# A change to a kernel

A Trainium2 kernel in Tile. Each change is traced through the code before it is run; then its result is given, and at the end why.

## The inputs

From the reference program:

~~~python
kernel_name = 'mk_gnn_resnorm_d1_gnn_r8_859a8e'
_drawn_inputs = setup_inputs
def setup_inputs(seed: int=0):
    np.random.seed(seed)
    _w = jnp.asarray
    def _rec_inputs():
        import jax
        import jax.numpy as jnp
        _gk = jax.random.key(seed)
        x = -0.0003713 + 1 * jax.random.normal(jax.random.fold_in(_gk, 1), (12500, 128), jnp.float32)
        src = jax.random.randint(jax.random.fold_in(_gk, 2), (200000,), 0, 12500, jnp.int32)
        dst = jax.random.randint(jax.random.fold_in(_gk, 3), (200000,), 0, 12500, jnp.int32)
        _o = jnp.argsort(dst, stable=True)
        src = src[_o]
        dst = dst[_o]
        edge_type_8 = jax.random.randint(jax.random.fold_in(_gk, 12), (200000,), 0, 8, jnp.int32)
        return (x, src, dst, edge_type_8)
    x, src, dst, edge_type_8 = _rec_inputs()
    def _L0_gnn_setup():
        import jax, jax.numpy as jnp
        import numpy as np
        N_NODES = 12500
        N_EDGES = 200000
        HIDDEN = 128
        N_REL = 8
        N_BASES = 8
        N_LAYERS = 2
        def _rgcn_conv(x, src, dst, et, basis, comp, root, bias):
            W = jnp.einsum('rb,bio->rio', comp, basis)
            xw = jnp.einsum('ni,rio->nro', x, W)
            msgs = xw[src, et]
            seg = dst * N_REL + et
            summed = jax.ops.segment_sum(msgs, seg, num_segments=N_NODES * N_REL)
            cnt = jax.ops.segment_sum(jnp.ones((msgs.shape[0],), x.dtype), seg, num_segments=N_NODES * N_REL)
            mean = summed / jnp.maximum(cnt, 1.0)[:, None]
            agg = mean.reshape(N_NODES, N_REL, HIDDEN).sum(axis=1)
            return agg + x @ root + bias
        key = jax.random.key(seed)
        ks = jax.random.split(key, 8)
        x = jax.random.normal(ks[0], (N_NODES, HIDDEN), dtype=jnp.float32)
        edge_index = jax.random.randint(ks[1], (2, N_EDGES), 0, N_NODES, dtype=jnp.int64)
        edge_type = jax.random.randint(ks[2], (N_EDGES,), 0, N_REL, dtype=jnp.int64)
        s = 1.0 / np.sqrt(HIDDEN)
        basis = jax.random.normal(ks[3], (N_LAYERS, N_BASES, HIDDEN, HIDDEN), dtype=jnp.float32) * s
        comp = jax.random.normal(ks[4], (N_LAYERS, N_REL, N_BASES), dtype=jnp.float32) * (1.0 / np.sqrt(N_BASES))
        root = jax.random.normal(ks[5], (N_LAYERS, HIDDEN, HIDDEN), dtype=jnp.float32) * s
        bias = jnp.zeros((N_LAYERS, HIDDEN), dtype=jnp.float32)
        return {'x': x, 'edge_index': edge_index, 'edge_type': edge_type, 'basis': basis, 'comp': comp, 'root': root, 'bias': bias}
    _L0_gnn_all = _L0_gnn_setup()
    _L0_gnn_in = {k: v for k, v in _L0_gnn_all.items() if k in ('basis', 'comp', 'root', 'bias')}
    del _L0_gnn_all
    return {'x': x, 'src': src, 'dst': dst, 'edge_type_8': edge_type_8, 'L0_gnn_basis': _L0_gnn_in['basis'], 'L0_gnn_comp': _L0_gnn_in['comp'], 'L0_gnn_root': _L0_gnn_in['root'], 'L0_gnn_bias': _L0_gnn_in['bias']}
def setup_inputs(seed=0):
    import zlib
    import numpy as np
    out = dict(_drawn_inputs(seed))
    spreads = {'L0_gnn_bias': (0.0, 0.1)}
    factors = {}
    for name, (base, spread) in spreads.items():
        noise = np.random.default_rng([zlib.crc32(name.encode()), seed]).standard_normal(out[name].shape)
        drawn = base * np.exp(spread * noise) if base else spread * noise
        out[name] = jnp.asarray(drawn.astype(out[name].dtype))
    for name, factor in factors.items():
        out[name] = (out[name] * factor).astype(out[name].dtype)
    return out
~~~

## The kernel

This version passes the check below. Parts that the changes do not touch are left out, as marked.

~~~python
from contextlib import ExitStack
import concourse.bass as bass
import concourse.tile as tile
from concourse import mybir
from concourse.masks import make_identity
from concourse._compat import with_exitstack
F32 = mybir.dt.float32
F16 = mybir.dt.float16
I32 = mybir.dt.int32
AF = mybir.ActivationFunctionType
ALU = mybir.AluOpType
AX = mybir.AxisListType
PSUM = bass.MemoryType.PSUM
DRAM = bass.MemoryType.DRAM
# ... lines 15 to 28 left out
):
    nc = tc.nc
    P = 128
    N, D = x.shape
    E = src.shape[0]
    L, NB = basis.shape[0], basis.shape[1]
    R = comp.shape[1]
    NT = (N + P - 1) // P
    G = 4
    NACC = 2
    T = -(-E // (P * G)) * G
    NG = T // G
# ... lines 41 to 45 left out
    const = ctx.enter_context(tc.tile_pool(name="g_const", bufs=1))
    dram = ctx.enter_context(tc.tile_pool(name="g_dram", bufs=1, space=DRAM))
    src_i = const.tile([P, T], I32, name="src_i")
    key_f = const.tile([P, T], F32, name="key_f")
# ... lines 50 to 52 left out
    with tc.tile_pool(name="g_edges", bufs=1) as ep:
# ... lines 54 to 65 left out
        nc.vector.scalar_tensor_tensor(key_f, fa, float(R), etf, op0=ALU.mult, op1=ALU.add)
# ... lines 67 to 72 left out
        nc.vector.scalar_tensor_tensor(hk_f, fb, float(R), etf, op0=ALU.mult, op1=ALU.add)
    ident = const.tile([P, P], F32, name="ident")
# ... lines 75 to 88 left out
    eps = const.tile([P, 1], F32, name="eps")
# ... lines 90 to 99 left out
    w_sb = const.tile([P, L, R + 1, D], F32, name="w_sb")
    bias_sb = const.tile([P, L, D], F32, name="bias_sb")
# ... lines 102 to 105 left out
    def weights():
        with tc.tile_pool(name="g_wload", bufs=1) as wp:
# ... lines 108 to 112 left out
            for l in range(L):
                b_sb = wp.tile([P, NB, D], F32, name="b_sb")
# ... lines 115 to 124 left out
        NF = N // P
        half = NF // 2
# ... lines 127 to 130 left out
    def edges(l, table, cnt):
        AHEAD = 3
        with ExitStack() as es:
            gp = es.enter_context(tc.tile_pool(name=f"g_gp{l}", bufs=AHEAD + 2))
            wk = es.enter_context(tc.tile_pool(name=f"g_wk{l}", bufs=2))
# ... lines 136 to 147 left out
            for g in range(NG):
# ... lines 149 to 153 left out
                same = wk.tile([P, G, P], F32, name="same", bufs=3)
                nc.vector.tensor_tensor(same, pk, key_f[:, ts].unsqueeze(2).to_broadcast([P, G, P]),
                                        op=ALU.is_equal)
                if l == 0:
# ... lines 158 to 171 left out
                    half = NT * R // 2
# ... lines 173 to 194 left out
    def nodes(l, h_sb):
        last = l == L - 1
        with ExitStack() as es:
            sp = es.enter_context(tc.tile_pool(name=f"g_sp{l}", bufs=2))
            wk = es.enter_context(tc.tile_pool(name=f"g_nw{l}", bufs=2))
            pt_p = es.enter_context(tc.tile_pool(name=f"g_pt{l}", bufs=2, space=PSUM))
            po_p = es.enter_context(tc.tile_pool(name=f"g_po{l}", bufs=2, space=PSUM))
            for nt in range(NT):
# ... lines 203 to 215 left out
                for r0 in range(0, R + 1, 4):
                    r1 = min(r0 + 4, R + 1)
                    pt = pt_p.tile([P, 4, P], F32, name=f"pt{r0}", bufs=2)
# ... lines 219 to 226 left out
                po = po_p.tile([P, D], F32, name="po")
# ... lines 228 to 239 left out
                st = wk.tile([P, nc.vector.BN_STATS_DIM], F32, name="st")
# ... lines 241 to 249 left out
    with tc.tile_pool(name="g_cntp", bufs=1, space=PSUM) as cp:
        cnt = cp.tile([P, 2, 512], F32, name="cnt")
        with tc.tile_pool(name="g_zp", bufs=1) as zp:
# ... lines 253 to 258 left out
        half = NT * R // 2
# ... lines 260 to 265 left out
class Plan:
    def __init__(self, tc, lanes):
# ... lines 268 to 271 left out
        for kind, n in lanes.items():
            for i in range(n):
                self.sems[kind, i] = tc.alloc_semaphore(f"s_{kind}{i}")
# ... lines 275 to 280 left out
    def add(self, eng, emit, reads=(), writes=(), lane=None, n=1):
        raw, war = {}, {}
        writes = list(writes) + [c for c in reads if c[0] in self.banks]
        def need(d, op):
            proc, at = self.ops[op][0:2]
# ... lines 286 to 314 left out
        for d, exact in ((raw, True), (war, False)):
            for p, at in d.items():
                if known.get(p, 0) >= at or waits.get(p, 0) >= at:
                    continue
                if p in self.signals and not exact:
                    later = [a for a in self.signals[p] if a >= at]
                    at = min(later) if later else at
                waits[p] = max(at, waits.get(p, 0))
# ... lines 323 to 327 left out
        for p, at in waits.items():
# ... lines 329 to 334 left out
        at = self.count[proc]
# ... lines 336 to 338 left out
        self.ops.append((proc, at, eng, emit, waits))
    seen = None
    last = None
    banks = ("ps", "py", "po", "pt", "ct")
    def emit(self):
        value = {e: {a: i + 1 for i, a in enumerate(sorted(s))} for e, s in self.signals.items()}
        for proc, at, eng, emit, waits in self.ops:
            for p, a in sorted(waits.items(), key=str):
                self.engines[eng].wait_ge(self.sems[p], value[p][a] if p in value else a)
            ins = emit()
            if proc != eng:
                for x in ins if isinstance(ins, list) else [ins]:
                    x.then_inc(self.sems[proc], 16)
            elif at in value[eng]:
                ins.then_inc(self.sems[eng], 1)
        for p in self.last:
            self.engines["SP"].wait_ge(self.sems[p], self.count[p])
# ... lines 356 to 362 stand in the diff
        return self.tiles[i], (self.name, i)
@with_exitstack
def ordered_path(
    ctx: ExitStack,
    tc: tile.TileContext,
    bad: bass.AP,
    x: bass.AP,
    src: bass.AP,
    dst: bass.AP,
    et: bass.AP,
    basis: bass.AP,
    comp: bass.AP,
    root: bass.AP,
    bias: bass.AP,
    out: bass.AP,
):
    nc = tc.nc
    P = 128
    N, D = x.shape
    E = src.shape[0]
    L, NB = basis.shape[0], basis.shape[1]
    R = comp.shape[1]
    NT = (N + P - 1) // P
    K = P // R
    T = -(-E // P)
    LAST = E - (T - 1) * P
    B = -(-T // P)
    BF = T // P
    TL = T - BF * P
    Q = 4
    NQ = -(-T // Q)
    G = 8
    NG = -(-T // G)
    GB = P // G
    HALO = 48
    C = P + 2 * HALO
# ... lines 399 to 412 stand in the diff
    kr = keep([P, B * P], F32, "kr")
    w = keep([P, B * P], F32, "w")
# ... lines 415 to 422 stand in the diff
    id_h = keep([P, P], F16, "id_h")
# ... lines 424 to 434 stand in the diff
    small = {n: keep([P, 1], t, n) for n, t in (
        ("nb_i", I32), ("nb_n", F32), ("p_in", I32), ("p_inf", F32), ("p_g", I32), ("p_gf", F32),
# ... lines 437 to 462 stand in the diff
    v1 = keep([P, P], F32, "v1")
    v2 = keep([P, P], F32, "v2")
    v3 = keep([P, P], F32, "v3")
    real = keep([P, B], F32, "real")
    part_f = keep([P, 1], F32, "part_f")
    span = keep([P, B], F32, "span")
    lsp = keep([P, 2], F32, "lsp")
    own = keep([P, B, GB], F32, "own")
    off = keep([P, B], F32, "off")
    o2 = keep([P, B], F32, "o2")
    nb_f = keep([1, 1], F32, "nb_f")
    plan = Plan(tc, {"hw": 8, "aq": 4, "gq": 3})
    plan.seen, plan.last = {}, {}
    def vec(emit, reads=(), writes=()):
        plan.add("DVE", emit, reads, writes)
    def act(emit, reads=(), writes=()):
        plan.add("ACT", emit, reads, writes)
    def pe(emit, reads=(), writes=()):
        plan.add("PE", emit, reads, writes)
    def pool(emit, reads=(), writes=()):
        plan.add("POOL", emit, reads, writes)
    def load(out_t, in_t, reads=(), writes=(), q="SP"):
        e = nc.sync if q == "SP" else nc.scalar
        plan.add(q, lambda: e.dma_start(out_t, in_t), reads, writes, lane="hw" if q == "SP" else "aq")
    def copy(out_t, in_t, reads, writes):
        act(lambda: nc.scalar.activation(out_t, in_t, AF.Copy), reads, writes)
    rows_g = {}
    def gather(l, q):
        if q >= NQ:
            return
        t, cell = rows_r.take()
        rows_g[l, q] = (t, cell)
        ids = idx if l == 0 else idy
        def emit():
            return [nc.gpsimd.indirect_dma_start(
                out=t[:, i - q * Q, :], out_offset=None, in_=x if l == 0 else y_d,
                in_offset=bass.IndirectOffsetOnAxis(ap=ids[:, i:i + 1], axis=0))
                for i in range(q * Q, min((q + 1) * Q, T))]
# ... lines 501 to 507 stand in the diff
        def emit0():
            return nc.vector.tensor_scalar(w_sb[:, l, r, :], b_sb[:, l, 0, :], comp_sb[:, c0:c0 + 1], None,
                                           op0=ALU.mult)
        vec(emit0, [("b_sb", l), "comp"], [("w", l, r)])
        for b in range(1, NB):
            vec(lambda b=b: nc.vector.scalar_tensor_tensor(
                w_sb[:, l, r, :], b_sb[:, l, b, :], comp_sb[:, c0 + b:c0 + b + 1], w_sb[:, l, r, :],
                op0=ALU.mult, op1=ALU.add), [], [("w", l, r)])
    def rows(a, t0, n, c0, c1):
        return bass.AP(tensor=a.tensor, offset=a.offset + t0 * P + c0, ap=[[P, n], [1, c1 - c0]])
    def blocks(a, b0, b1, c0, c1):
        return bass.AP(tensor=a.tensor, offset=a.offset + b0 * P * P + c0,
                       ap=[[P, P], [P * P, b1 - b0], [1, c1 - c0]])
# ... lines 521 to 531 left out
    def start():
# ... lines 533 to 542 left out
        vec(lambda: nc.vector.memset(src_i[:, BF, :], 0), [], [("pad", "src")])
        vec(lambda: nc.vector.memset(ex[:, BF, :], R), [], [("pad", "ex")])
        vec(lambda: nc.vector.tensor_scalar(ident, jmp, 0.0, None, op0=ALU.is_equal), ["jmp"], ["ident"])
        for q, a, t, nm in (("ACT", dst, dx, "dx"), ("SP", et, ex, "ex")):
            load(t[0:1, 0, HALO:], rows(a, 0, 1, 0, P + HALO), [], [(nm, 0, 1)], q)
            load(t[1:113, 0, :], rows(a, 1, 112, -HALO, P + HALO), [], [(nm, 0, 2)], q)
            load(t[113:P, 0, :], rows(a, 113, P - 113, -HALO, P + HALO), [], [(nm, 0, 3)], q)
        load(src_i[:, 1:BF, :], blocks(src, 1, BF, 0, P), [], [("src", b) for b in range(1, BF)])
        load(src_i[:TL - 1, BF, :], rows(src, BF * P, TL - 1, 0, P), [("pad", "src")], [("src", BF)])
        load(src_i[TL - 1:TL, BF, :LAST], rows(src, T - 1, 1, 0, LAST), [("pad", "src")], [("src", BF, 1)])
        load(comp_sb, bass.AP(tensor=comp.tensor, offset=comp.offset, ap=[[0, P], [1, L * R * NB]]), [],
             ["comp"], "ACT")
        load(b_sb[:, 0], basis[0].rearrange("b i o -> i b o"), [], [("b_sb", 0)])
# ... lines 556 to 563 stand in the diff
    def turned(by, dst_t, name, src_t, src_c, b0, b1, skip=0):
        pt, pc = pt_b
        nb = b1 - b0
        def emit():
            for b in range(nb):
                last = nc.tensor.transpose(pt[:, b, :], src_t[:, b, :], ident)
            return last
        pe(emit, [src_c, "ident"], [pc])
        o = dst_t[:, b0 * P + skip:b1 * P]
        i = pt[:, :nb, :].rearrange("p b t -> p (b t)")[:, skip:]
        cells = [(name, b) for b in range(b0, b1)]
# ... lines 575 to 580 left out
        vec(lambda: nc.vector.tensor_copy(t[:, :b1 - b0, :], src_i[:, b0:b1, :]), ends("src", b0, b1), [c])
        turned("DVE", idx, "idx", t, c, b0, b1, Q if b0 == 0 else 0)
    def counts(i):
# ... lines 584 to 586 left out
        dxc = ends("dx", b0, b1) + ([("dx", 0, n) for n in (1, 2, 3)] if b0 == 0 else [])
# ... lines 588 to 592 left out
        vec(lambda: nc.vector.tensor_single_scalar(low[:, :nb], dx[:, bs], 255, op=ALU.bitwise_and), dxc, ["low"])
# ... lines 594 to 596 left out
        for s0 in range(1, HALO, S4):
            ss = range(s0, min(s0 + S4, HALO))
            eq, ec = eqs.take()
# ... lines 600 to 603 left out
            def emit(ss=ss, eq=eq, s0=s0):
                for s in ss:
                    nc.tensor.matmul(ct[:, :nb, :], id_h, eq[:, s - s0, :nb, main], start=(s == 1), stop=False)
                    last = nc.tensor.matmul(ct[:, :nb, :], id_h, eq[:, s - s0, :nb, HALO - s:HALO + P - s],
                                            start=False, stop=(s == HALO - 1))
                return last
            pe(emit, [ec + (s - s0,) for s in ss] + ["id_h"], [cc])
            yield
        rel, rc = turns.take()
# ... lines 613 to 635 left out
        pt, pc = pt_b
        def emit():
            for b in range(nb):
                last = nc.tensor.transpose(pt[:, b, :], nr[:, b, :], ident)
            return last
# ... lines 641 to 644 left out
    def where():
        dxc = ends("dx", 0, B) + [("dx", 0, n) for n in (1, 2, 3)] + [("pad", "dx")]
# ... lines 647 to 658 left out
        pt, pc = pt_b
        pf = pt.rearrange("p b t -> p (b t)")[:, :B * GB]
        pe(lambda: nc.tensor.matmul(pf, sel.rearrange("p g k -> p (g k)"), spread.rearrange("p b g -> p (b g)"),
                                    start=True, stop=True), ["sel", "spread"], [pc])
        for b in range(B):
            vec(lambda b=b: nc.vector.tensor_scalar(base[:, b], iota_f[:, :GB].rearrange("p (a c) -> p a c", c=2),
                                                    64.0, float(b * P * GB // 2 - P), op0=ALU.mult, op1=ALU.add),
                ["iota"], [("base", b)])
        bc = [("base", b) for b in range(B)]
        vec(lambda: nc.vector.tensor_scalar(base[:, :, :, 1], base[:, :, :, 1], 64.0, None, op0=ALU.add), bc, ["base"])
        vec(lambda: nc.vector.tensor_tensor(pos.rearrange("p b g -> p (b g)"), pf,
                                            base.rearrange("p b a c -> p (b a c)"), op=ALU.subtract),
            [pc, "base"] + bc, ["pos"])
        vec(lambda: nc.vector.tensor_scalar(pos, pos, small["p_rf"], None, op0=ALU.add), ["p_rf"], ["pos"])
    def check_edges(b):
        dxc = [("dx", b), ("dx", b, 1), ("dx", b, 2), ("dx", b, 3), ("pad", "dx")]
        for emit, r, wr in (
            (lambda: nc.vector.tensor_tensor(v1, dx[:, b, HALO + 1:HALO + P + 1], dx[:, b, main], op=ALU.is_lt),
             dxc, "v1"),
            (lambda: nc.vector.tensor_tensor(v2, dx[:, b, 2 * HALO:2 * HALO + P], dx[:, b, main], op=ALU.subtract),
             dxc, "v2"),
            (lambda: nc.vector.tensor_scalar(v3, v2, 250.0, None, op0=ALU.is_gt), ["v2"], "v3"),
            (lambda: nc.vector.tensor_tensor(v1, v1, v3, op=ALU.max), ["v3"], "v1"),
            (lambda: nc.vector.tensor_scalar(v3, v2, 1.0, None, op0=ALU.is_lt), ["v2"], "v3"),
            (lambda: nc.vector.tensor_tensor(v1, v1, v3, op=ALU.max), ["v3"], "v1"),
            (lambda: nc.vector.tensor_reduce(fails[:, b:b + 1], v1, axis=AX.X, op=ALU.max), ["v1"], ("fails", b)),
        ):
            vec(emit, r, [wr])
    def check_span():
        dxc = ends("dx", 0, B) + [("dx", 0, n) for n in (1, 2, 3)] + [("pad", "dx")]
        for emit, r, wr in (
            (lambda: nc.vector.tensor_copy(part_f, part), ["part"], "part_f"),
            (lambda: nc.vector.memset(real, 1.0), [], "real"),
            (lambda: nc.vector.tensor_scalar(real[:, BF:B], part_f, float(TL - 1), None, op0=ALU.is_lt),
             ["part_f"], "real"),
            (lambda: nc.vector.tensor_tensor(span, dx[:, :, HALO + P - 1], dx[:, :, HALO], op=ALU.subtract),
             dxc, "span"),
            (lambda: nc.vector.tensor_scalar(span, span, float(K - 1), None, op0=ALU.is_gt), [], "span"),
            (lambda: nc.vector.tensor_tensor(span, span, real, op=ALU.mult), ["real"], "span"),
            (lambda: nc.vector.tensor_reduce(fails[:, B:B + 1], span, axis=AX.X, op=ALU.max), ["span"], ("fails", B)),
            (lambda: nc.vector.tensor_tensor(lsp[:, 0:1], dx[:, BF, HALO + LAST - 1:HALO + LAST],
# ... lines 700 to 707 left out
    def check_place():
        for emit, r, wr in (
            (lambda: nc.vector.tensor_scalar(real[:, BF:B], part_f, float(TL), None, op0=ALU.is_lt),
             ["part_f"], "real"),
            (lambda: nc.vector.tensor_tensor(own, base.rearrange("p b a c -> p b (a c)"),
                                             mine[:, None, :].to_broadcast([P, B, GB]), op=ALU.mult),
             ["base", "mine"], "own"),
# ... lines 715 to 722 left out
        ):
            vec(emit, r, [wr])
    def check_all():
        pt, pc = pt_b
        pb = pt.rearrange("p b t -> p (b t)")
        pe(lambda: nc.tensor.matmul(pb[0:1, :B + 3], ones, fails, start=True, stop=True),
           ["ones"] + [("fails", b) for b in range(B + 3)], [pc])
        vec(lambda: nc.vector.tensor_reduce(nb_f, pb[0:1, :B + 3], axis=AX.X, op=ALU.max), [pc], ["nb_f"])
        vec(lambda: nc.vector.tensor_copy(bad, nb_f), ["nb_f"], ["bad"])
    def rows_of(j):
        return min(P, N - j * P)
    def tiles_of(g):
# ... lines 735 to 741 stand in the diff
        t, cell = dm_r.take()
        dms[l, q] = (t, cell)
        wide, ids = (P, kr) if l == 0 else (2 * P, near)
        def emit():
            for i in range(q * Q, q * Q + in_quad(q)):
                last = nc.vector.tensor_scalar(t[:, i - q * Q, :wide], cols[:, :wide], ids[:, i:i + 1],
                                               w[:, i:i + 1], op0=ALU.is_equal, op1=ALU.mult)
# ... lines 749 to 776 stand in the diff
        s, sc = s_b[q % 2]
        def emit():
            for i in range(in_quad(q)):
                last = nc.tensor.matmul(s[:, i, :], t[:, i, :], d[:, i, :P], start=True, stop=True)
            return last
        pe(emit, [c, dc], [sc])
        g = q * Q // G
        if g not in sT:
            sT[g] = sT_r.take()
        o, oc = sT[g]
        k0 = q * Q - g * G
# ... lines 788 to 795 stand in the diff
        t, c = sT.pop(g)
        y, yc = y_b
        def emit():
            for r in range(R):
                last = nc.tensor.matmul(y[:m], t[:, r, :nt, :].rearrange("p t k -> p (t k)"), w_sb[:, 0, r, :],
                                        start=(r == 0), stop=(r == R - 1))
            return last
        pe(emit, [c + (0,), c + (1,)] + [("w", 0, r) for r in range(R)], [yc])
        o, oc = ys[g] = ys_r.take()
        copy(o[:m], y[:m], [yc], [oc])
    def place_in(g):
        m = tiles_of(g) * K
        t, c = pl[g] = pl_r.take()
        vec(lambda: nc.vector.tensor_scalar(t[:m], cols[:m], pos[:m, g // (2 * R), g % (2 * R):g % (2 * R) + 1],
                                            None, op0=ALU.is_equal), ["cols", "pos"], [c])
    def place(g):
# ... lines 812 to 863 stand in the diff
        a, ac = acc[k]
        n = in_quad(q)
# ... lines 866 to 916 stand in the diff
        for _ in range(n):
            if next(gen, gen) is gen:
                return True
        return False
    start()
    sources(0, 1)
    vec(lambda: nc.vector.tensor_copy(id_h, ident), ["ident"], ["id_h"])
    vec(lambda: nc.vector.memset(eps, 1e-5), [], ["eps"])
    vec(lambda: nc.vector.memset(ones, 1.0), [], ["ones"])
    vec(lambda: nc.vector.tensor_single_scalar(small["nb_i"], part, G, op=ALU.add), ["part"], ["nb_i"])
    vec(lambda: nc.vector.tensor_single_scalar(small["nb_i"], small["nb_i"], 4, op=ALU.logical_shift_right), [], ["nb_i"])
    vec(lambda: nc.vector.tensor_copy(small["nb_n"], small["nb_i"]), ["nb_i"], ["nb_n"])
    vec(lambda: nc.vector.tensor_scalar(small["nb_n"], small["nb_n"], float(P), float(-P), op0=ALU.mult, op1=ALU.add),
        [], ["nb_n"])
# ... lines 931 to 941 stand in the diff
        weight(0, r)
    def prep():
        for i in range(1, len(groups)):
            if i + 1 < len(groups):
                sources(*groups[i + 1])
                yield
            yield from counts(i)
    parts = prep()
# ... lines 950 to 956 stand in the diff
        if q == 1:
            where()
        if q % 2 == 0 and g > 0:
            place_in(g - 1)
# ... lines 961 to 977 stand in the diff
            weight(1, q)
        if parts is not None:
            if run(parts, 2):
                parts = None
# ... lines 982 to 1021 stand in the diff
def kernel_body(
    ctx: ExitStack,
    tc: tile.TileContext,
    x: bass.AP,
    src: bass.AP,
    dst: bass.AP,
    et: bass.AP,
    basis: bass.AP,
    comp: bass.AP,
    root: bass.AP,
    bias: bass.AP,
    out: bass.AP,
# ... lines 1034 to 1043 left out
def kernel(**inputs):
# ... lines 1045 to 1051 left out
    for name in _INS:
        a = _np.ascontiguousarray(inputs[name])
        arrays[f"in_{name}_dram"] = a
        args.append(nc.dram_tensor(f"in_{name}_dram", a.shape, _mybir.dt.from_np(a.dtype), kind="ExternalInput").ap())
    for i, (shape, dtype) in enumerate(_OUTS):
        dt = _mybir.dt.from_np(_np.dtype(dtype))
        args.append(nc.dram_tensor(f"out_{i}_dram", shape, dt, kind="ExternalOutput").ap())
# ... lines 1059 to 1063 left out
~~~

## The check

Each version is built for the chip and then run in the instruction-level simulator with its race detector on. The run must end, and the outputs must be finite and agree with the reference within bounds. A version can fail by a data race, a semaphore race, a deadlock, NaN or inf, wrong values, a read of memory that it has not written, or a refusal by the build. The simulator fills memory that was never written with NaN and refuses most reads of bytes that still belong to an earlier tile. Tile gives a tile its slot at its first write; tiles of one tag take their slots in the order in which the code first writes them, while other ready work may be reordered; a deadlock over slots is found when the kernel is built.

## Change 1, to the kernel above

~~~diff
--- before.py
+++ after.py
@@ -356,7 +356,7 @@
 class Ring:
     def __init__(self, pool, n, shape, dtype, name):
         self.name, self.at = name, 0
-        self.tiles = [pool.tile(shape, dtype, name=f"{name}{i}") for i in range(n)]
+        self.tiles = n if pool is None else [pool.tile(shape, dtype, name=f"{name}{i}") for i in range(n)]
     def take(self):
         i = self.at
         self.at = (i + 1) % len(self.tiles)
@@ -399,14 +399,17 @@
     S4 = 4
     AHEAD = 12
     H = R // 2
-    assert D == P and R * K == P and B == BF + 1 and 1 < TL and LAST < P and BF % 4 == 0
+    S = 8
+    GN = P * S
+    NX = -(-N // GN)
+    HA = 8
+    assert D == P and R * K == P and B == BF + 1 and 1 < TL and LAST < P and BF % 4 == 0 and NQ % 2 == 1 and N % 2 == 0
     main = slice(HALO, HALO + P)
     const = ctx.enter_context(tc.tile_pool(name="const", bufs=1))
     dram = ctx.enter_context(tc.tile_pool(name="dram", bufs=1, space=DRAM))
     psum = ctx.enter_context(tc.tile_pool(name="psum", bufs=1, space=PSUM))
     def keep(shape, dtype, name):
         return const.tile(shape, dtype, name=name)
-    hT_d = dram.tile([NT * P, P], F32, name="hT_d")
     y_d = dram.tile([N * R, D], F32, name="y_d")
     idx = keep([P, B * P], I32, "idx")
     idy = keep([P, B * P], I32, "idy")
@@ -415,8 +418,7 @@
     near = keep([P, B * P], F32, "near")
     pos = keep([P, B, 2 * R], F32, "pos")
     w_sb = keep([P, L, R + 1, D], F32, "w_sb")
-    bias_sb = keep([P, D], F32, "bias_sb")
-    bias_t = keep([P, 1], F32, "bias_t")
+    bias_t = keep([P, L], F32, "bias_t")
     eps = keep([P, 1], F32, "eps")
     ones = keep([P, 1], F32, "ones")
     ident = keep([P, P], F32, "ident")
@@ -424,11 +426,35 @@
     jmp = keep([P, P], I32, "jmp")
     iota_f = keep([P, 2 * P], F32, "iota_f")
     part = keep([P, 1], I32, "part")
-    dx = keep([P, B, C], I32, "dx")
-    ex = keep([P, B, C], I32, "ex")
-    src_i = keep([P, B, P], I32, "src_i")
+    over = {}
+    at = HA * P
+    def early(n, dtype, name, cells):
+        nonlocal at
+        over[name] = (at, at + n, cells)
+        at += n
+        return lambda arena: arena[:, over[name][0]:over[name][1]].bitcast(dtype)
+    tu_f = [early(4 * P, F32, f"tu{i}", [("tu", i)] + [("tu", i, b) for b in range(4)]) for i in range(3)]
+    eq_f = [early(S4 * 4 * C // 2, F16, f"eq{i}", [("eq", i, s) for s in range(S4)]) for i in range(2)]
+    low_f = early(4 * C, I32, "low", ["low"])
+    key_f = early(4 * C // 2, F16, "key", ["key"])
+    b_f = early(L * NB * D, F32, "b_sb", [("b_sb", l) for l in range(L)])
+    src_f = early(B * P, I32, "src_i", [("src", b) for b in range(B)] + [("src", BF, 1), ("pad", "src")])
+    dx_f = early(B * C, I32, "dx", [("dx", b) for b in range(B)] + [("dx", 0, n) for n in (1, 2, 3)]
+                 + [("dx", BF, 1), ("pad", "dx")])
+    ex_f = early(B * C, I32, "ex", [("ex", b) for b in range(B)] + [("ex", 0, n) for n in (1, 2, 3)]
+                 + [("ex", BF, 1), ("pad", "ex")])
+    arena = keep([P, max(at, NT * P)], F32, "arena")
+    hT = arena[:, :NT * P]
+    dx, ex = (f(arena).rearrange("p (b c) -> p b c", b=B) for f in (dx_f, ex_f))
+    src_i = src_f(arena).rearrange("p (b c) -> p b c", b=B)
+    b_sb = b_f(arena).rearrange("p (l b d) -> p l b d", l=L, b=NB)
+    key = key_f(arena).rearrange("p (b c) -> p b c", b=4)
+    low = low_f(arena).rearrange("p (b c) -> p b c", b=4)
+    turns = Ring(None, [f(arena).rearrange("p (b c) -> p b c", b=4) for f in tu_f], None, None, "tu")
+    eqs = Ring(None, [f(arena).rearrange("p (s b c) -> p s b c", s=S4, b=4) for f in eq_f], None, None, "eq")
+    def h_cells(j):
+        return [("h", j)] + [c for a, b, cells in over.values() if a < (j + 1) * P and b > j * P for c in cells]
     comp_sb = keep([P, L * R * NB], F32, "comp_sb")
-    b_sb = keep([P, L, NB, D], F32, "b_sb")
     first = keep([P, B], F32, "first")
     mine = keep([P, GB], F32, "mine")
     base = keep([P, B, GB // 2, 2], F32, "base")
@@ -437,26 +463,21 @@
         ("p_r", I32), ("p_rf", F32))}
     sel = keep([P, G, K], F32, "sel")
     spread = keep([P, B, GB], F32, "spread")
-    key = keep([P, 4, C], F16, "key")
-    low = keep([P, 4, C], I32, "low")
-    eqs = Ring(const, 2, [P, S4, 4, C], F16, "eq")
-    turns = Ring(const, 3, [P, 4, P], F32, "tu")
     rows_r = Ring(const, AHEAD + 2, [P, Q, D], F32, "rows")
     dm_r = Ring(const, 4, [P, Q, 2 * P], F32, "dm")
     sT_r = Ring(const, 3, [P, R, G, K], F32, "sT")
     pl_r = Ring(const, 3, [P, 2 * P], F32, "pl")
     ys_r = Ring(const, 3, [P, D], F32, "ys")
-    hin_r = Ring(const, 5, [P, D], F32, "h_in")
-    hT_r = Ring(const, 3, [P, P], F32, "hT")
-    h_r = Ring(const, 3, [P, D], F32, "h")
-    yc_r = Ring(const, 3, [P, P], F32, "y_col")
+    carry_r = Ring(const, 3, [P, P], F32, "carry")
+    v_r = Ring(const, 3, [P, P], F32, "v")
     yr_r = Ring(const, 2, [P, R, D], F32, "y_row")
-    xs_r = Ring(const, 4, [P, D], F32, "xs")
-    st_r = Ring(const, 3, [P, nc.vector.BN_STATS_DIM + nc.vector.BN_AGGR_DIM + 1], F32, "st")
+    xg_r = Ring(const, 2, [P, S, D], F32, "x_g")
+    wide_r = Ring(const, 2, [P, GN], F32, "wide")
+    st_r = Ring(const, 2, [P, 4, nc.vector.BN_STATS_DIM + nc.vector.BN_AGGR_DIM + 1], F32, "st")
     cols = psum.tile([P, 2 * P], F32, name="cols")
     s_b = [(psum.tile([P, Q, P], F32, name=f"s{i}"), ("ps", i)) for i in range(2)]
     y_b = (psum.tile([P, D], F32, name="y"), ("py", 0))
-    po_b = [(psum.tile([P, D], F32, name=f"po{i}"), ("po", i)) for i in range(2)]
+    po_b = [(psum.tile([P, 4, P], F32, name=f"po{i}"), ("po", i)) for i in range(2)]
     pt_b = (psum.tile([P, 4, P], F32, name="pt"), ("pt", 0))
     ct_b = (psum.tile([P, 4, P], F32, name="ct"), ("ct", 0))
     fails = keep([P, B + 3], F32, "fails")
@@ -501,7 +522,7 @@
         b = q * Q // P
         reads = ["idx0" if l == 0 and q == 0 else ("idx", b)] if l == 0 else [("idy", b)]
         if l == 1 and q == 0:
-            reads += [("y_d", j) for j in range(NT)]
+            reads += [("y_d", j) for j in range(NT - 2)] + [("y_d", j, k) for j in (NT - 2, NT - 1) for k in (0, 1)]
         plan.add("POOL", emit, reads, [cell], lane="gq", n=min(Q, T - q * Q))
     def weight(l, r):
         c0 = (l * R + r) * NB
@@ -556,8 +577,9 @@
         load_ends(*groups[1])
         for l in range(L):
             load(w_sb[:, l, R, :], root[l], [], [("w", l, R)], "ACT")
-        load(bias_sb, bass.AP(tensor=bias.tensor, offset=bias.offset, ap=[[0, P], [1, D]]), [], ["bias"], "ACT")
-        load(bias_t, bass.AP(tensor=bias.tensor, offset=bias.offset + D, ap=[[1, P], [1, 1]]), [], ["bias_t"], "ACT")
+        for l in range(L):
+            load(bias_t[:, l:l + 1], bass.AP(tensor=bias.tensor, offset=bias.offset + l * D, ap=[[1, P], [1, 1]]), [],
+                 [("bias_t", l)], "ACT")
         load(b_sb[:, 1], basis[1].rearrange("b i o -> i b o"), [], [("b_sb", 1)])
         for g in groups[2:]:
             load_ends(*g)
@@ -735,7 +757,8 @@
         return min(G, T - g * G)
     def in_quad(q):
         return min(Q, T - q * Q)
-    dms, h_in, hT, po, sT, ys, pl = {}, {}, {}, {}, {}, {}, {}
+    dms, sT, ys, pl = {}, {}, {}, {}
+    acc, carry, xs, xT, wide = {}, {}, {}, {}, {}
     def onehot(l, q):
         if q >= NQ:
             return
@@ -749,28 +772,41 @@
             return last
         b = q * Q // P
         vec(emit, ["cols", ("kr" if l == 0 else "near", b), ("wt", b)], [cell])
-    def load_block(j):
-        if j >= NT:
+    def shape_of(n):
+        m = min(GN, N - n * GN)
+        return (P, S) if m == GN else (m // 2, 2)
+    def in_rows(a, n):
+        p, k = shape_of(n)
+        return a[n * GN:n * GN + p * k, :].rearrange("(p s) d -> p (s d)", s=k)
+    def load_x(n):
+        if n >= NX:
             return
+        p, k = shape_of(n)
+        t, c = xs[n] = xg_r.take()
+        load(t[:p, :k, :].rearrange("p s d -> p (s d)"), in_rows(x, n), [], [c])
+    def by_slot(t, n):
+        p, k = shape_of(n)
+        return t[:, :p * k].rearrange("f (p s) -> f s p", s=k)
+    def turn_x(n, h):
+        p, k = shape_of(n)
+        t, c = xs[n]
+        if h == 0:
+            xT[n] = wide_r.take()
+        o, oc = xT[n]
+        pt, pc = pt_b
+        m = min(4, k)
+        def emit():
+            for s in range(m):
+                last = nc.tensor.transpose(pt[:, s, :p], t[:p, 4 * h + s, :], ident[:p, :p])
+            return last
+        pe(emit, [c, "ident"], [pc])
+        copy(by_slot(o, n)[:, 4 * h:4 * h + m, :], pt[:, :m, :p], [pc], [oc + (h,)])
+    def x_cols(j):
         n = rows_of(j)
-        t, c = h_in[j] = hin_r.take()
-        load(t[:n], x[j * P:j * P + n, :], [], [c])
-    def turn_block(j):
-        n = rows_of(j)
-        t, c = h_in[j]
-        o, oc = hT[j] = hT_r.take()
-        pt, pc = pt_b
-        pe(lambda: nc.tensor.transpose(pt[:, 0, :n], t[:n, :], ident[:n, :n]), [c, "ident"], [pc])
-        copy(o[:, :n], pt[:, 0, :n], [pc], [oc])
-    def open_block(j):
-        n = rows_of(j)
-        t, c = hT.pop(j)
-        p, pc = po[j] = po_b[j % 2]
-        pe(lambda: nc.tensor.matmul(p[:n], t[:, :n], w_sb[:, 0, R, :], start=True, stop=False),
-           [c, ("w", 0, R)], [pc])
-    def pair(g):
-        j0 = g // 2 - 1 + g % 2
-        return [(c, j0 + c) for c in range(2) if 0 <= j0 + c < NT]
+        o, oc = xT[j * P // GN]
+        return o[:, j * P % GN:j * P % GN + n], [oc + (0,), oc + (1,)]
+    def two_blocks(g):
+        return (g + 1) // 2 - 1
     def means(q):
         t, c = rows_g.pop((0, q))
         d, dc = dms.pop((0, q))
@@ -788,8 +824,6 @@
         n = in_quad(q)
         copy(o[:, :, k0:k0 + n, :].rearrange("p r t k -> p t r k"),
              s[:, :n, :].rearrange("p t (r k) -> p t r k", k=K), [sc], [oc + (q % 2,)])
-    def fresh(g):
-        return [j for _, j in pair(g) if j not in po]
     def product(g):
         nt = tiles_of(g)
         m = nt * K
@@ -812,52 +846,78 @@
         m = tiles_of(g) * K
         t, c = pl.pop(g)
         o, oc = ys.pop(g)
-        closed = [j for _, j in pair(g) if g == min(2 * j + 2, NG - 1)]
+        k = two_blocks(g)
+        opens = g == 0 or two_blocks(g - 1) != k
+        last = g == NG - 1 or two_blocks(g + 1) != k
+        if opens:
+            b, bc = po_b[k % 2]
+            acc[k] = b.rearrange("p t d -> p (t d)")[:, :2 * P], bc
+        a, ac = acc[k]
+        root_in = opens and k >= 0
+        reads = [c, oc]
+        if root_in:
+            xt, xc = x_cols(k)
+            reads += xc + [("w", 0, R)]
         def emit():
-            for k, j in pair(g):
-                n = rows_of(j)
-                last = nc.tensor.matmul(po[j][0][:n], t[:m, k * P:k * P + n], o[:m], start=False,
-                                        stop=(j in closed))
-            return last
-        pe(emit, [c, oc], [po[j][1] for _, j in pair(g)])
-        return closed
-    def close_block(j):
+            ins = nc.tensor.matmul(a, o[:m], t[:m], start=opens, stop=last and not root_in)
+            if root_in:
+                ins = nc.tensor.matmul(a[:, :rows_of(k)], w_sb[:, 0, R, :], xt, start=False, stop=last)
+            return ins
+        pe(emit, reads, [ac])
+        if last:
+            n = finish(0, k)
+            if n is not None:
+                table(k)
+    def finish(l, k):
+        a, ac = acc.pop(k)
+        if k + 1 < NT:
+            nt, ncell = carry[k + 1] = carry_r.take()
+            act(lambda: nc.scalar.activation(nt, a[:, P:], AF.Identity, bias=bias_t[:, l:l + 1]),
+                [ac, ("bias_t", l)], [ncell])
+        if k < 0:
+            return None
+        n = rows_of(k)
+        v, vc = v_r.take()
+        t, c = carry.pop(k)
+        h = hT[:, k * P:k * P + n]
+        if l == 0:
+            res, rc = x_cols(k)
+            o, oc = h, h_cells(k)
+        else:
+            res, rc = h, [("h", k)]
+            g = k * P // GN
+            if g not in wide:
+                wide[g] = wide_r.take()
+            o, oc = wide[g][0][:, k * P % GN:k * P % GN + n], [wide[g][1] + (k,)]
+        vec(lambda: nc.vector.tensor_add(v[:, :n], a[:, :n], t[:, :n]), [ac, c], [vc])
+        vec(lambda: nc.vector.scalar_tensor_tensor(o, v[:, :n], 0.0, res, op0=ALU.max, op1=ALU.add),
+            [vc] + rc, oc)
+        return n
+    def table(j):
         n = rows_of(j)
-        p, pc = po[j]
-        t, c = h_in.pop(j)
-        h, hc = h_r.take()
-        vec(lambda: nc.vector.tensor_add(h[:n], p[:n], bias_sb[:n]), [pc, "bias"], [hc])
-        vec(lambda: nc.vector.scalar_tensor_tensor(h[:n], h[:n], 0.0, t[:n], op0=ALU.max, op1=ALU.add), [c], [hc])
-        pt, pc2 = pt_b
-        yc, ycc = yc_r.take()
         yr, yrc = yr_r.take()
-        def turn():
-            pe(lambda: nc.tensor.transpose(pt[:, 0, :n], h[:n, :], ident[:n, :n]), [hc, "ident"], [pc2])
-            copy(yc[:, :n], pt[:, 0, :n], [pc2], [ycc])
-            load(hT_d[j * P:(j + 1) * P, :n], yc[:, :n], [ycc], [("hT_d", j)])
+        split = j >= NT - 2
         def half(k):
-            pe(lambda: nc.tensor.matmul(pt[:n].rearrange("p r d -> p (r d)"), yc[:, :n],
+            hb, bc = ct_b if split and k == 1 else pt_b
+            pe(lambda: nc.tensor.matmul(hb[:n].rearrange("p r d -> p (r d)"), hT[:, j * P:j * P + n],
                                         w_sb[:, 1, k * H:(k + 1) * H, :].rearrange("p r d -> p (r d)"),
                                         start=True, stop=True),
-               [ycc] + [("w", 1, r) for r in range(k * H, (k + 1) * H)], [pc2])
-            copy(yr[:n, k * H:(k + 1) * H, :], pt[:n], [pc2], [yrc + (k,)])
-            if k == 1:
+               [("h", j)] + [("w", 1, r) for r in range(k * H, (k + 1) * H)], [bc])
+            if split and k == 1:
+                vec(lambda: nc.vector.tensor_copy(yr[:n, H:, :], hb[:n]), [bc], [yrc + (k,)])
+            else:
+                copy(yr[:n, k * H:(k + 1) * H, :], hb[:n], [bc], [yrc + (k,)])
+            if split:
+                load(y_d[j * P * R:(j * P + n) * R, :].rearrange("(p r) d -> p r d", r=R)[:, k * H:(k + 1) * H, :],
+                     yr[:n, k * H:(k + 1) * H, :], [yrc + (k,)], [("y_d", j, k)])
+            elif k == 1:
                 load(y_d[j * P * R:(j * P + n) * R, :].rearrange("(p r) d -> p (r d)", r=R),
                      yr[:n].rearrange("p r d -> p (r d)"), [yrc + (0,), yrc + (1,)], [("y_d", j)])
-        todo.extend([turn, lambda: half(0), lambda: half(1)])
+        todo.extend([lambda: half(0), lambda: half(1)])
     todo = []
-    acc, carry, hTs, xs, vs = {}, {}, {}, {}, {}
     acc_b = [(s_b[0][0].rearrange("p t d -> p (t d)")[:, :2 * P], s_b[0][1]),
              (s_b[1][0].rearrange("p t d -> p (t d)")[:, :2 * P], s_b[1][1]),
              (ct_b[0].rearrange("p t d -> p (t d)")[:, :2 * P], ct_b[1])]
-    def load2(k):
-        if not 0 <= k < NT:
-            return
-        n = rows_of(k)
-        t, c = hTs[k] = hin_r.take()
-        load(t[:, :n], hT_d[k * P:(k + 1) * P, :n], [("hT_d", k)], [c])
-        t, c = xs[k] = xs_r.take()
-        load(t[:n], x[k * P:k * P + n, :], [], [c])
     def add_rows(q, k, opens, last):
         t, c = rows_g.pop((1, q))
         d, dc = dms.pop((1, q))
@@ -866,51 +926,51 @@
         root_in = opens and k >= 0
         reads = [c, dc]
         if root_in:
-            ht, hc = hTs[k]
+            ht, hc = hT[:, k * P:k * P + rows_of(k)], ("h", k)
             reads += [hc, ("w", 1, R)]
         def emit():
             for i in range(n):
                 ins = nc.tensor.matmul(a, t[:, i, :], d[:, i, :], start=(opens and i == 0),
                                        stop=(last and i == n - 1))
                 if i == 0 and root_in:
-                    nc.tensor.matmul(a[:, :rows_of(k)], w_sb[:, 1, R, :], ht[:, :rows_of(k)], start=False, stop=False)
+                    nc.tensor.matmul(a[:, :rows_of(k)], w_sb[:, 1, R, :], ht, start=False, stop=False)
             return ins
         pe(emit, reads, [ac])
-    def finish(k):
-        a, ac = acc.pop(k)
-        if k + 1 < NT:
-            nt, ncell = carry[k + 1] = hT_r.take()
-            act(lambda: nc.scalar.activation(nt, a[:, P:], AF.Identity, bias=bias_t), [ac, "bias_t"], [ncell])
-        if k < 0:
-            return
-        n = rows_of(k)
-        v, vc = vs[k] = yc_r.take()
-        t, c = carry.pop(k)
-        ht, hc = hTs.pop(k)
-        vec(lambda: nc.vector.tensor_add(v[:, :n], a[:, :n], t[:, :n]), [ac, c], [vc])
-        vec(lambda: nc.vector.scalar_tensor_tensor(v[:, :n], v[:, :n], 0.0, ht[:, :n], op0=ALU.max, op1=ALU.add),
-            [hc], [vc])
-    def norm(k):
-        if k < 0:
-            return
-        n = rows_of(k)
-        v, vc = vs.pop(k)
-        xt, xc = xs.pop(k)
-        p, pc = po_b[k % 2]
-        h, hc = h_r.take()
+    def norm(n, h):
+        p, k = shape_of(n)
+        m = min(4, k)
+        vt, vc = wide[n]
+        xt, xc = xs[n]
+        b, bc = po_b[h]
         st, sc = st_r.take()
-        o, oc = ys_r.take()
-        S, A = nc.vector.BN_STATS_DIM, nc.vector.BN_AGGR_DIM
-        pe(lambda: nc.tensor.transpose(p[:n, :], v[:, :n], ident), [vc, "ident"], [pc])
-        vec(lambda: nc.vector.tensor_add(h[:n], p[:n, :], xt[:n]), [pc, xc], [hc])
-        vec(lambda: nc.vector.bn_stats(st[:n, :S], h[:n]), [hc], [sc])
-        vec(lambda: nc.vector.bn_aggr(st[:n, S:S + A], st[:n, :S]), [], [sc])
-        act(lambda: nc.scalar.activation(st[:n, S + A:], st[:n, S + 1:S + 2], AF.Sqrt, bias=eps[:n]),
-            [sc, "eps"], [sc + (1,)])
-        vec(lambda: nc.vector.reciprocal(st[:n, S + A:], st[:n, S + A:]), [], [sc + (1,)])
-        vec(lambda: nc.vector.tensor_scalar(o[:n], h[:n], st[:n, S:S + 1], st[:n, S + A:], op0=ALU.subtract,
-                                            op1=ALU.mult), [hc, sc, sc + (1,)], [oc])
-        load(out[k * P:k * P + n, :], o[:n], [oc], [("out", k)])
+        z = xt[:p, 4 * h:4 * h + m, :]
+        zc = xc + (h,)
+        A, M = nc.vector.BN_STATS_DIM, nc.vector.BN_AGGR_DIM
+        def emit():
+            for s in range(m):
+                last = nc.tensor.transpose(b[:p, s, :], by_slot(vt, n)[:, 4 * h + s, :], ident)
+            return last
+        def add():
+            blocks_in = range(n * S, min(n * S + S, NT))
+            pe(emit, [vc + (j,) for j in blocks_in] + ["ident"], [bc])
+            vec(lambda: nc.vector.tensor_add(z, b[:p, :m, :], z), [bc, xc], [zc])
+        def stats():
+            for s in range(m):
+                vec(lambda s=s: nc.vector.bn_stats(st[:p, s, :A], z[:, s, :]), [zc], [sc + (s,)])
+            for s in range(m):
+                vec(lambda s=s: nc.vector.bn_aggr(st[:p, s, A:A + M], st[:p, s, :A]), [sc + (s,)], [sc + (s, 1)])
+            act(lambda: nc.scalar.activation(st[:p, :m, A + M], st[:p, :m, A + 1], AF.Sqrt, bias=eps[:p]),
+                [sc + (s, 1) for s in range(m)] + ["eps"], [sc + (9,)])
+        def scale():
+            vec(lambda: nc.vector.reciprocal(st[:p, :m, A + M], st[:p, :m, A + M]), [], [sc + (9,)])
+            for s in range(m):
+                vec(lambda s=s: nc.vector.tensor_scalar(z[:, s, :], z[:, s, :], st[:p, s, A:A + 1],
+                                                        st[:p, s, A + M:], op0=ALU.subtract, op1=ALU.mult),
+                    [sc + (9,), sc + (s, 1)], [zc] if s == m - 1 else [])
+        def store():
+            load(in_rows(out, n), xt[:p, :k, :].rearrange("p s d -> p (s d)"), [xc + (i,) for i in range(h + 1)],
+                 [("out", n), xc])
+        todo.extend([add, stats, scale] + ([store] if h == (k - 1) // 4 else []))
     def sup(q):
         return (q * Q + G) // (2 * G) - 1
     def run(gen, n):
@@ -931,11 +991,12 @@
     copy(cols, iota_f, ["iota"], ["cols"])
     for q in range(AHEAD):
         gather(0, q)
-    load_block(0)
-    load_block(1)
+    load_x(0)
     run(counts(0), 99)
     sources(*groups[1])
-    turn_block(0)
+    for h in range(S // 4):
+        turn_x(0, h)
+    load_x(1)
     for q in range(2):
         onehot(0, q)
     for r in range(R):
@@ -950,7 +1011,7 @@
     later = [lambda b=b: check_edges(b) for b in range(B)]
     later += [check_span, check_place, check_all]
     later.reverse()
-    for q in range(NQ):
+    for q in range(NQ - 1):
         g = q * Q // G
         gather(0, q + AHEAD)
         onehot(0, q + 2)
@@ -961,17 +1022,13 @@
         means(q)
         if q % 2 == 0:
             if g > 0:
-                for j in fresh(g - 1):
-                    open_block(j)
                 product(g - 1)
-        else:
-            if g > 0:
-                for j in place(g - 1):
-                    close_block(j)
-            for j in fresh(g):
-                if j not in hT:
-                    turn_block(j)
-                load_block(j + 1)
+        elif g > 0:
+            place(g - 1)
+            k, n = two_blocks(g - 1), two_blocks(g - 1) // S + 1
+            if k % S == S // 2 and g % 2 == 1 and n < NX:
+                todo.extend([lambda n=n, h=h: turn_x(n, h) for h in range(-(-shape_of(n)[1] // 4))])
+                todo.append(lambda n=n: load_x(n + 1))
         if q % 4 != 3 and todo:
             todo.pop(0)()
         if q < R:
@@ -982,40 +1039,48 @@
         elif later:
             later.pop()()
     g = NG - 1
-    for j in place(g - 1):
-        close_block(j)
-    product(g)
-    place_in(g)
     while todo:
         todo.pop(0)()
-    for j in place(g):
-        close_block(j)
+    place_in(g - 1)
+    product(g - 1)
+    place_in(g)
+    means(NQ - 1)
+    place(g - 1)
+    todo.pop(0)()
+    product(g)
+    todo.pop(0)()
+    place(g)
     while todo:
         todo.pop(0)()
     for q in range(AHEAD):
         gather(1, q)
-    load2(0)
+    for n in range(2):
+        load_x(n)
     for q in range(2):
         onehot(1, q)
-    due = []
     for q in range(NQ):
         k = sup(q)
         gather(1, q + AHEAD)
+        if q + AHEAD == NQ - 1:
+            pool(lambda: nc.gpsimd.drain())
         onehot(1, q + 2)
         opens = q == 0 or sup(q - 1) != k
         last = q == NQ - 1 or sup(q + 1) != k
         if opens:
             acc[k] = acc_b[k % 3]
-            load2(k + 1)
         add_rows(q, k, opens, last)
-        for d in due:
-            norm(d)
-        due = []
+        if todo:
+            todo.pop(0)()
         if last:
-            finish(k)
-            due.append(k)
-    for d in due:
-        norm(d)
+            finish(1, k)
+            n = k // S
+            if k >= 0 and (k % S == S - 1 or k == NT - 1):
+                for h in range(-(-shape_of(n)[1] // 4)):
+                    norm(n, h)
+                if n + 2 < NX:
+                    todo.append(lambda n=n: load_x(n + 2))
+    while todo:
+        todo.pop(0)()
     with tc.tile_critical():
         plan.emit()
 @with_exitstack
~~~

### Trace

1. Hunks in order.
- `Ring` accepts ready-made tiles when `pool is None`.
- New constants `S`, `GN`, `NX`, `HA`. `hT_d` and `bias_sb` go; `bias_t` becomes `[P, L]`.
- `dx`, `ex`, `src_i`, `b_sb`, `key`, `low`, `tu`, `eq` become views of one `arena`, whose low columns also hold `hT`.
- New rings `carry`, `v`, `x_g`, `wide`, and a changed `st`. `po_b` grows to a full bank.
- The layer-1 gather reads split `y_d` cells. Bias loads are per layer.
- `load_x`, `turn_x`, `x_cols` and `two_blocks` replace the block loads. `place` accumulates transposed. `finish` serves both layers. `table` and `norm` are rewritten.
- The main loop stops at `NQ - 1` with a new tail. Layer 1 gains a Pool drain and grouped norms.

2. Constants: N=12500 gives NT=98 with a last block of 84 rows. T=1563, LAST=64, BF=12, TL=27, B=13, NQ=391, NG=196, K=16, C=224. GN=1024, NX=13, and `shape_of(12)` is (106, 2), 212 rows ending at 12500. The assert holds: 391 is odd and N is even.

3. Arena layout in fp32 columns: tu 1024-2560, eq to 6144, low to 7040, key to 7488, b_sb to 9536, src to 11200, dx to 14112, ex to 17024. F16 views: eq has 1792*2 = 3584 = 4*4*224 elements and key has 448*2 = 896 = 4*224. Every rearrange divides.

4. Is there room? Per partition, in bytes padded to 32:
- five index arrays 33280, pos 832, w_sb 9216, bias/eps/ones/part 128, ident+id_h+jmp+iota 2304;
- arena 68096, comp 512, first+mine 128, base 832, small 256, sel+spread 1344;
- rows 28672, dm 16384, sT 12288, pl 3072, ys 1536, carry+v 3072, yr 8192, x_g+wide 16384, st 320;
- fails 64, v1-v3 1536, and the rest 1184.

The sum is 209632. The Trainium skill's SBUF page gives about 208 KiB usable, 212992. It fits by about 3,200 bytes, enough for a small `bad` tile; any other outer tile is not printed. PSUM is cols, two s, y, two po, pt, ct: eight banks.

5. Can `hT` overwrite early data still needed? Block 8 (column 1024, tu0) is written by `finish(0, 8)`, which closes with g=18, placed at q=39. `run(parts, 2)` allows 78 steps before that. `counts` has 12 trips of its s0 loop plus hidden yields, over three or four remaining groups: roughly 50 to 67 steps. The yields and `groups` are left out, so this count is an estimate, but it lies inside the budget. eq begins at block 20 and closes near q=87. `weight(1, q)` reads b_sb only for q<8, while b_sb starts at block 58. The `later` checks number 16 and end near q=50, while dx starts at block 87, near q=355. Program order is right.

6. Is that reuse ordered by semaphores? The writer lists `h_cells(k)`, every early cell whose range meets the block, including `("eq", i, s)`, matching `ec + (s - s0,)`. Even for a hidden cell name, the writing DVE op follows `[ac, c]`, a wait on a PE accumulation later in the queue than every early transpose. Matmuls complete in order by the TensorE page, so earlier PE reads have ended.

7. `place` by hand. g=0: k=-1, opens and last, bank `po_b[1]`; `finish` makes `carry[0]` with bias and returns None. g=1 opens k=0 in `po_b[0]`, `start=True` over 256 columns, then the root matmul into the first 128 columns without start; g=2 stops. g=193 and 194 serve k=96; g=195 has nt=3, m=48, opens and closes k=97 in `po_b[1]`, the root matmul carrying the stop over 84 columns. Operand shapes: `o[:m]` is [m,128] and `t[:m]` is [m,256], giving features by 256 nodes. Bias enters once, through the carry. Banks alternate, so no start clears an open sum.

8. ACT reads `a[:, P:]` and DVE reads `a[:, :n]` of one bank: a collision? `writes = list(writes) + [c for c in reads if c[0] in self.banks]` makes bank reads exclusive, and `("po", i)`, `("ps", i)`, `("ct", 0)` all qualify.

9. `x_cols`: row `p*S+s` is loaded to partition p, slot s; `by_slot` writes it to column p*S+s. Correct also for (106, 2). `turn_x(1, ·)` is queued at q=23 (k=4, g=11) behind two table items, runs by about q=28, and is first needed by `place(17)` at q=37. n=12 is queued at k=92, before k=96. Each new `wide` slot was last read at k=8(n-1)-1. `load_x(n + 1)` lands in the slot whose transposes are already issued and share cell `c`. The unwritten `oc + (1,)` of n=12 is merely stale.

10. Tail: the loop ends at q=389, having done `place(193)`. Remaining: `place_in(194)`, `product(194)`, `place_in(195)`, `means(390)`, `place(194)`. `onehot(0, 390)` was issued at q=388 and gather 390 at q=378. `place(194)` appends two table items, so both `todo.pop(0)()` calls find one. `carry[97]` exists before `place(195)`.

11. `table`: `hT` [128,n] against 512 weight columns, one bank. For j=96 and 97, writes are `("y_d", j, 0)` and `(…, 1)`, exactly the cells `gather(1, 0)` reads; others write `("y_d", j)` when k==1. Later gathers follow on the same Pool queue after that wait.

12. Layer 1 `wide` cells change to `+ (k,)`. Is old data guarded? Layer 0 took 13 slots, so g=0 takes slot 1 and g=2 takes it again. The write for k=16 shares no cell with `norm(0)`'s transposes. However its `v` depends on PE sums for k=16, issued after those transposes: `todo` pops once per q, with 32 q per group against about 15 items. PE's order closes this.

13. `norm`: `add` waits for every wide cell in `range(n * S, min(n * S + S, NT))`, then DVE adds one PSUM input and one SBUF input. Square root waits for each `sc + (s, 1)`; reciprocal writes `(9,)`. `scale` marks only the last slice, but the store waits for that op, behind its predecessors on DVE. `store` names `xc` as written, so `load_x(n + 2)` waits for it. For n=12 the store comes at h=0. All 12500 rows go out once.

14. `nc.gpsimd.drain()` at q=378 has no cells and waits for nothing later. All plan waits point backward, so no cycle appears. Bias columns are [P,1] fp32, legal for ACT.

15. Weighing: nothing printed fails. The riskiest access is `hT` written over the early buffers, closed by `o, oc = h, h_cells(k)` and the PE wait in `[ac, c]`. Residual doubt lies in the margin of about 3,200 bytes and the unseen yields. The forecast is a pass.

Verdict before the run: it passes the check (chance of passing: 80 in 100).

### Result

The version deadlocked.

~~~text
DeadlockException: Deadlock detected!
Tile v1_148 (needed by I-76632, InstNoOp from kernel.py::1084) is waiting for a slot of tag 'v1' (without tag= or offset=, a tile's tag is its name) of pool 'const' (bufs=1); all of that tag's slots are held by v1_129.
Tile v2_149 (needed by I-76632, InstNoOp from kernel.py::1084) is waiting for a slot of tag 'v2' (without tag= or offset=, a tile's tag is its name) of pool 'const' (bufs=1); all of that tag's slots are held by v2_130.
If the tiles on a line above must be live at the same time, raise bufs= for their tag or give some of them another tag.
  line 1124, in kernel: with _tile.TileContext(nc) as tc:
~~~

## Trying a fix

The message names two tags of pool 'const' with one slot each, 'v1' and 'v2'. The holders are v1_129 and v2_130, the waiters v1_148 and v2_149, and all are needed by one instruction, I-76632, so no release can come first. `Ring` names its tiles `f"{name}{i}"`; the change's `v_r = Ring(const, 3, [P, P], F32, "v")` therefore makes v0, v1 and v2. Counting on from v2_130, y_row, x_g, wide and st take 131 to 138, the PSUM tiles 139 to 146, `fails` 147, and `keep([P, P], F32, "v1")` is 148. A tile's tag is its name, so the ring collides with the check buffers. Both sets must be live; the ring needs its own name. Renaming it touches one line; no other printed ring name collides.

~~~diff
--- before.py
+++ after.py
@@ -470,5 +470,5 @@
     ys_r = Ring(const, 3, [P, D], F32, "ys")
     carry_r = Ring(const, 3, [P, P], F32, "carry")
-    v_r = Ring(const, 3, [P, P], F32, "v")
+    v_r = Ring(const, 3, [P, P], F32, "vsum")
     yr_r = Ring(const, 2, [P, R, D], F32, "y_row")
     xg_r = Ring(const, 2, [P, S, D], F32, "x_g")
~~~

With tags vsum0 to vsum2 every printed tile of `const` has a slot of its own, so the build should place all of them at once. Two more slots of 512 bytes are now really taken; the trace's total of 209632 bytes already counted both sets, which leaves about 3,200. The cell names stay unique among printed ones. The remaining risk is a space refusal over the two added slots, or a race that the deadlock hid, chiefly in the reuse of `arena`. Chance of passing: 80 in 100.

The patched version passed the check.

The run confirms that the shared names were the fault; the patched version was not run on a chip. It cures the clash and gives up no overlap and no part of the change. The cause's "all are needed by one instruction" goes too far: the message ties only v1_148 and v2_149 to I-76632. That the holders cannot be released first rests on the code instead: every printed use of both sets goes through `plan`, and `plan.emit()` stands in one `with tc.tile_critical():`. Renaming the kept tiles would also separate the tags. That the pass settles the reuse of `arena` on its own is not shown.

## Why change 1 failed

The deciding rule is in the message: without `tag=` or `offset=`, a tile's tag is its name, and `const`, opened with `bufs=1`, has one slot for each tag. Before the change, the ring in this place was `yc_r`, named "y_col", and no printed ring used the prefix "v", so the kept `v1` and `v2` had their tags to themselves.

On a chip. The build stops while the instructions are being ordered, so no program exists and nothing reaches a chip.

The trace in hindsight. Step 4 went wrong. It listed "carry+v 3072" and "v1-v3 1536" in one sum as separate storage and never expanded the ring's names. With shared tags the pool holds 1024 bytes less: 208608 by that sum, not 209632; the larger total describes the patched version. The step answers a question of space, not of slots.

Step 14 repeated the omission: "All plan waits point backward, so no cycle appears" covers the semaphore waits of `Plan` only. Slot waits belong to Tile and were never examined.

Step 1 listed the new rings but not the tags that they generate. In step 15 the sentence "nothing printed fails" and the forecast are false, since the two colliding names are printed. Its doubt lay in the space margin and the unseen yields, neither of which the message concerns.

Step 12 also miscounts, without bearing on this fault: a full group in layer 1 queues at most eight `todo` items, not about 15. These are `add`, `stats` and `scale` for each of two halves, one `store` and one `load_x`, so its conclusion about the 32 pops holds with more room. The list in step 10 of what remains after the loop leaves out `product(195)` and `place(195)`, which the tail does issue; this too has no bearing on the fault.

To carry over. When a change adds a ring or any helper that builds tile names from a prefix and an index, write out every generated name and compare it with the other names in that pool. The build deadlocks when more tiles of one tag must be live at once than the tag has slots. Without `tag=` or `offset=` the tag is the name, so with `bufs=1` two such tiles of one name are enough; here one critical block needed both.
